# A change to a kernel

A Trainium2 kernel in raw Bass. Each change is traced through the code before it is run; then its result is given, and at the end why.

## The inputs

The reference program's inputs, by name, type and shape:

~~~text
x: float32 [12500, 64]
src: int32 [200000]
dst: int32 [200000]
edge_attr_32: float32 [200000, 32]
edge_weight: float32 [200000]
edge_weight_n2: float32 [200000]
L0_gnn_Wf1: float32 [160, 64]
L0_gnn_bf1: float32 [64]
L0_gnn_Ws1: float32 [160, 64]
L0_gnn_bs1: float32 [64]
L0_gnn_gw1: float32 [64]
L0_gnn_gb1: float32 [64]
L0_gnn_gm1: float32 [64]
L0_gnn_Wf2: float32 [160, 64]
L0_gnn_bf2: float32 [64]
L0_gnn_Ws2: float32 [160, 64]
L0_gnn_bs2: float32 [64]
L0_gnn_gw2: float32 [64]
L0_gnn_gb2: float32 [64]
L0_gnn_gm2: float32 [64]
L1_gnn_W: float32 [64, 64]
L1_gnn_b: float32 [64]
L1_gnn_deg_coeff: float32 [2]
L1_gnn_coeff_param: float32 [3]
L1_gnn_scale_param: float32 [1]
~~~

## The kernel

This version passes the check below. Parts that the changes do not touch are left out, as marked.

~~~python
from contextlib import ExitStack
import numpy as np
import concourse.bass as bass
from concourse import mybir
P = 128
N, E, D, DA = 12500, 200000, 64, 32
TILES = 4
COLS = TILES * P
NT = -(-N // P)
NP = NT * P
GROUPS = 2 * (-(-E // (4 * COLS)))
PAIRS = GROUPS // 2
HALF = GROUPS * COLS
EP = 2 * HALF
SLOTS = 2 * TILES
CH = 7
CHUNKS = NT // CH
CP = CHUNKS // 2
CW = CH * D
SEARCH = 448
SC_COLS = 5
S_COLS = 100
SEARCHES = S_COLS // (2 * SC_COLS)
ACCS = 4
RUNS = SLOTS // ACCS
AROWS = NP + P
PADS_FROM = (N - (P - 1) * NT) * D
ZW = AROWS // P * D // 2
ZI = 49 * D
CLEARS = 2 * ACCS + 1 + EP // P * D // ZI
GATE_MIN = -44.0
EPS = 1e-5
SIM_EPS = 1e-8
SLOPE = 0.01
assert NT % (2 * CH) == 0 and SEARCH * SEARCH == EP and NT + 1 <= S_COLS and N > (P - 1) * NT
ALU = mybir.AluOpType
ACT = mybir.ActivationFunctionType
AX = mybir.AxisListType
# ... lines 39 to 42 left out
class Steps:
    def __init__(self, engine, sem):
        self.engine, self.sem, self.total, self.k, self.at = engine, sem, 0, 0, 0
    def begin(self, trip=0, per=0):
        self.at, self.k = self.total + trip * per, 0
    def end(self, trips=1, per=None):
        assert per is None or per == self.k, (per, self.k)
        self.total += trips * self.k
        self.at, self.k = self.total, 0
    def then(self, instruction):
        self.k += 1
        instruction.then_inc(self.sem, 1)
        self.engine.wait_ge(self.sem, self.at + self.k)
def gnn(nc, x, dst_rows, dst_blocks, dst_prev, block_last, seam_dst, src_g, src_e, dst_e, adj_e, deg_e,
        attr_t, conv, W, b, deg_coeff, coeff_param, scale_param, out):
    with ExitStack() as ctx:
        def sb(name, shape, dt=F32):
            return ctx.enter_context(nc.sbuf_tensor(name, shape, dt))
        def psum(name, shape):
            return ctx.enter_context(nc.psum_tensor(name, shape, F32))
        def sem(name):
            return ctx.enter_context(nc.semaphore(name))
        def two(name):
            return [sem(f"{name}_{i}") for i in range(2)]
        def dram(name, shape, dt=F32):
            return nc.dram_tensor(name, shape, dt).ap()
# ... lines 69 to 79 left out
        before = sb("before", [P, P])
# ... lines 81 to 97 left out
        H = sb("H", [P, NT * D])
        X = sb("X", [P, NT * D])
# ... lines 100 to 104 left out
        tmp = sb("tmp", [P, CW])
# ... lines 106 to 116 left out
        G = sb("G", [P, 2, SLOTS * D])
        xd_t = sb("xd_t", [P, 2, COLS])
        arena = sb("arena", [P, 17600])
        def carve():
            at = [0]
            def tile(*shape, dt=F32):
                n = int(np.prod(shape))
                view = arena[:, at[0]:at[0] + n]
                at[0] += n
                if dt != F32:
                    view = view.bitcast(dt)
                names = "abc"[:len(shape)]
                sizes = dict(zip(names[1:], shape[1:]))
                return view.rearrange(f"p ({' '.join(names)}) -> p {' '.join(names)}", **sizes) if len(shape) > 1 else view
            return tile
# ... lines 132 to 137 left out
        block_of, first, valid = tile(S_COLS), tile(S_COLS), tile(NT)
# ... lines 139 to 156 left out
        put = tile(2, SLOTS * D)
# ... lines 158 to 173 left out
        s_dve = sem("dve_steps")
# ... lines 175 to 183 left out
        s_pnodes = sem("put_nodes_ready")
        s_stage = sem("stage_ready")
        s_scat = sem("node_columns_scattered")
        s_table = two("chunk_stored")
        s_gnodes = sem("get_nodes_ready")
# ... lines 189 to 193 left out
        s_hcopy = sem("h_copied")
# ... lines 195 to 208 left out
        s_out_st = two("result_stored")
        s_idx = two("idx_loaded")
        s_load = two("group_loaded")
        s_attr = two("attr_loaded")
# ... lines 213 to 215 left out
        s_scan = sem("dst_rows_carried")
        s_gt = sem("src_rows_turned")
        s_xs = sem("src_rows_copied")
        s_gates = sem("gates_ready")
        s_fold = sem("gates_clamped")
        s_soft = sem("softplus_ready")
        s_lns = sem("gates_activated")
        s_msg = sem("messages_ready")
        s_sumt = sem("messages_summed")
        s_turned = sem("sums_turned")
        s_sums = sem("sums_copied")
        s_stored = two("sums_stored")
        s_wt = sem("wc_turned")
        s_wc = sem("wc_copied")
        s_sq = sem("squares_ready")
        s_n2 = sem("norm_products_ready")
        s_nn = sem("norm_product_roots")
        s_used = sem("src_rows_used")
        s_srcf = sem("src_float")
        s_srcb = sem("src_spread")
        s_equal = sem("equal_ready")
        s_pidx = sem("put_idx_ready")
        s_wm = sem("weighted_ready")
        s_comb = sem("combined")
        s_put = sem("put_ready")
        s_added = [sem(f"added_{a}") for a in range(ACCS)]
        by_two = [s_bidx, s_pnodes, s_stage, s_gnodes, s_hcopy, s_lnv, s_lnr, s_z, s_zt, s_ztc, s_wh, s_whc,
                  s_fused, s_result, s_injt, s_scan, s_gt, s_xs, s_gates, s_fold, s_soft, s_lns, s_msg,
                  s_sumt, s_turned, s_sums, s_wt, s_wc, s_sq, s_n2, s_nn, s_used, s_srcf, s_srcb,
                  s_equal, s_pidx, s_wm, s_comb, s_put]
        by_sp = [s_table, s_out_st, s_stored]
        def done(rnd, h, buf, back=0):
            return h * 2 + (rnd * GROUPS + buf + 3 - back)
        def cdone(rnd, h, buf, back=0):
            return h * 2 + (rnd * CHUNKS + buf + 3 - back)
        def scattered(rnd, h, buf, column=CH):
            return h * (32 * CH) + 16 * (rnd * NT + buf * CH + column)
        def tabled(rnd, h, back=0):
            return h * 16 + 16 * (rnd * CP + 2 - back)
        def stored(rnd, h, back=0):
            return h * 16 + 16 * (rnd * PAIRS + 2 - back)
        def loaded(layer, h):
            return h * 48 + 48 * (layer * PAIRS + 1)
        def loaded_one(amount, layer, h):
            return h * amount + amount * (layer * PAIRS + 1)
        def gathered(layer, h):
            return h * (16 * SLOTS) + 16 * SLOTS * (layer * PAIRS + 1)
        def added(h, buf, run):
            return h * (32 * RUNS) + 16 * (buf * RUNS + run)
        def put_before(engine, h, buf):
            for a in range(ACCS):
                if not at_start(h):
                    engine.wait_ge(s_added[a], added(h, buf, 0) - 16 * RUNS)
        def at_start(h):
            return isinstance(h, int) and h == 0
        def all_trips(engine, body, trips):
            body(0)
            with engine.Fori(1, trips) as i:
                body(i)
        def chunk(h, buf):
            return ds(h * (2 * CW) + buf * CW, CW)
        def ccols(h, buf):
            return ds(h * (2 * CH) + buf * CH, CH)
        def nodes(ap):
            return ap.rearrange("(p t) f -> p (t f)", p=P)
        def by_node(ap):
            return ap.rearrange("p (c f) -> p c f", f=D)
        def across(ap, n):
            return ap.unsqueeze(1).to_broadcast([P, n, ap.shape[1]])
        def along(ap, n):
            return ap.unsqueeze(2).to_broadcast([P, ap.shape[1], n])
        def turned(ap, j):
            return ap.rearrange("p (q j) -> p q j", j=TILES)[:, :, j]
        def pipeline(engine, *stages, steps=None, per=0):
            def step(i, buf):
                for stage_, lag in stages:
                    h = i + (buf - lag) // 2
                    if not isinstance(h, int) or 0 <= h < PAIRS:
                        stage_(h, (buf - lag) % 2)
            lags = [lag for _, lag in stages]
            head, tail = max(1, -(-max(lags) // 2)), PAIRS - -(min(lags) // 2)
            if steps:
                steps.begin()
            for k in range(2 * head):
                step(k // 2, k % 2)
            if steps:
                steps.end()
            with engine.Fori(head, tail) as i:
                if steps:
                    steps.begin(i - head, per)
                step(i, 0)
                step(i, 1)
            if steps:
                steps.end(tail - head, per)
                steps.begin()
            for k in range(2 * tail, GROUPS + max(lags)):
                step(k // 2, k % 2)
            if steps:
                steps.end()
        block = ctx.enter_context(nc.Block())
        @block.sync
        def _(sp):
            def load(out_, in_, s):
                sp.dma_start(out_, in_).then_inc(s, 16)
            load(last_i, block_last.to_broadcast([P, SEARCH]), s_search)
            load(dst_now, dst_rows, s_search)
# ... lines 322 to 331 left out
            load(coef_in[:, 5:6], scale_param.to_broadcast([P, 1]), s_edges)
            sp.wait_ge(s_same_set, 1)
            load(same_d.rearrange("(p c) -> p c", p=P), same_all[:], s_same)
            sp.wait_ge(s_tiles, 1)
            for layer, (Wf, bf, Ws, bs, gw, gb, gm) in enumerate(conv):
                for k, (w, bias) in enumerate(((Wf, bf), (Ws, bs))):
# ... lines 338 to 346 left out
            load(w_lin[D:D + 1, :], b, s_weights)
            sp.wait_ge(s_same, 16)
            for layer in range(3):
                sp.wait_ge(s_scat, 16 * NT * (layer + 1))
                sp.wait_ge(s_sget, 16 * (layer + 1))
                load(inj_d[1:2, :], seam_get[0:1, :], s_sput)
                sp.wait_ge(s_sput, 16 * (layer + 1))
                def load_idx(h, buf):
                    if not at_start(h):
                        if layer < 2:
                            sp.wait_ge(s_gath[buf], gathered(layer, h - 1))
                        else:
                            sp.wait_ge(s_used, done(0, h, buf, 2))
                    load(idx[:, buf], src_g[:, ds((h * 2 + buf) * SLOTS, SLOTS)], s_idx[buf])
                def load_group(h, buf):
                    g = h * 2 + buf
                    sp.wait_ge(s_scan, done(layer, h, buf, 2))
                    load(inj[:, buf], inj_groups[ds(g, 1)].rearrange("a p c -> p (a c)"), s_load[buf])
                    load_same(same, s_load, g, buf)
                    if layer < 2:
                        sp.wait_ge(s_gates, done(layer, h, buf, 2))
                        load(attr[0:2 * DA, buf], attr_t[ds(g, 1)].rearrange("a k c -> k (a c)"), s_attr[buf])
                def load_same(tile_, s, g, buf):
                    for half in range(2):
                        load(tile_[half * D:(half + 1) * D, buf],
                             same_groups[ds(g + half * GROUPS, 1), :].to_broadcast([D, COLS]), s[buf])
                def load_again(h, buf):
                    sp.wait_ge(s_sumt, done(layer, h, buf, 2))
                    load_same(same_sum, s_same_sum, h * 2 + buf, buf)
                def store_sums(h, buf):
                    g = h * 2 + buf
                    sp.wait_ge(s_sums, done(layer, h, buf))
                    load(sums_groups[ds(g, 1)].rearrange("a p c -> p (a c)"), sums[:, buf], s_stored[buf])
                if layer == 2:
                    load_idx(0, 0)
                    load_idx(0, 1)
                    pipeline(sp, (load_group, 0), (load_idx, -2))
                    break
                load_idx(0, 0)
                load_idx(0, 1)
                pipeline(sp, (load_group, 0), (load_idx, -2), (load_again, 1), (store_sums, 3))
                for buf in range(2):
                    sp.wait_ge(s_stored[buf], stored(layer, PAIRS - 1))
                load(seam_row[:], sums_d[EP - 2:EP - 1, :].to_broadcast([P, D]), s_seam)
                table_out = nodes((h_d, wh_d)[layer])
                with sp.Fori(0, CP) as i:
                    for buf in range(2):
                        sp.wait_ge(s_stage, cdone(layer + 1, i, buf))
                        load(table_out[:, chunk(i, buf)], stage[:, buf], s_table[buf])
                if layer == 0:
                    sp.wait_ge(s_hcopy, cdone(0, CP - 1, 1))
                    load(H[P - 1:P, PADS_FROM:NT * D], zeros[0:1, 0:NT * D - PADS_FROM], s_pads)
            for a in range(ACCS):
                sp.wait_ge(s_added[a], 16 * GROUPS * RUNS)
            with sp.Fori(0, CP) as i:
                for buf in range(2):
                    sp.wait_ge(s_fused, cdone(0, i, buf, 2))
                    for a in range(ACCS):
                        load(fin[:, buf, a], nodes(acc_d[a][0:NP])[:, chunk(i, buf)], s_fin[buf])
                for buf in range(2):
                    sp.wait_ge(s_result, cdone(0, i, buf))
                    load(nodes(out)[:, chunk(i, buf)], z[:, buf], s_out_st[buf])
            for buf in range(2):
                sp.wait_ge(s_out_st[buf], 16 * (CP + 1))
        @block.gpsimd
        def _(pool):
            pool.memset(ident[:], 0.0).then_inc(s_pool, 1)
            pool.memset(before[:], 1.0).then_inc(s_pool, 1)
            pool.wait_ge(s_pool, 2)
            pool.affine_select(out=ident[:], in_=ident[:], compare_op=ALU.not_equal, fill=1.0, base=0,
                               pattern=[[-1, P]], channel_multiplier=1).then_inc(s_pool, 1)
            pool.affine_select(out=before[:], in_=before[:], compare_op=ALU.is_gt, fill=0.0, base=0,
                               pattern=[[-1, P]], channel_multiplier=1).then_inc(s_pool, 1)
            pool.iota(node_id_i[:], pattern=[[1, S_COLS]], base=0, channel_multiplier=NT).then_inc(s_pool, 1)
            pool.iota(drop_i[:, 0:1], pattern=[[1, 1]], base=EP, channel_multiplier=1).then_inc(s_pool, 1)
            pool.iota(drop_i[:, 1:2], pattern=[[1, 1]], base=NP, channel_multiplier=1).then_inc(s_pool, 1)
            def wait(s, value):
                pool.wait_ge(s, value)
                pool.sem_inc(s_ptick, 1)
            def gather(out_, table_in, index, s):
                pool.indirect_dma_start(out_, None, table_in, bass.IndirectOffsetOnAxis(ap=index, axis=0)).then_inc(s, 16)
            with pool.Fori(0, SEARCHES) as i:
                for buf in range(2):
                    wait(s_bidx, cdone(0, i, buf))
                    for c in range(SC_COLS):
                        gather(block_rows[:, buf, c], dst_blocks, block_idx[:, buf, c:c + 1], s_rows[buf])
            for layer in range(3):
                if layer == 0:
                    pool.wait_ge(s_cleared, 16 * CLEARS)
                def put_rows(h):
                    for buf in range(2):
                        wait(s_pnodes, cdone(layer, h, buf))
                        wait(s_stage, cdone(layer, h, buf))
                        for c in range(CH):
                            if layer or buf or c or not at_start(h):
                                wait(s_scat, scattered(layer, h, buf, c))
                            pool.indirect_dma_start(
                                inj_d, bass.IndirectOffsetOnAxis(ap=put_nodes[:, buf, c:c + 1], axis=0),
                                stage[:, buf, c * D:(c + 1) * D], None).then_inc(s_scat, 16)
                all_trips(pool, put_rows, CP)
                table_in = (x, h_d, wh_d)[layer]
                if layer:
                    for buf in range(2):
                        pool.wait_ge(s_table[buf], tabled(layer - 1, CP - 1))
                else:
                    pool.wait_ge(s_edges, 16 * 8)
                if layer:
                    pool.wait_ge(s_sput, 16 * layer)
                gather(seam_get[:], table_in, seam_idx[:], s_sget)
                def gather_group(h, buf):
                    wait(s_idx[buf], h * 16 + 16 * (layer * PAIRS + 1))
                    if layer < 2:
                        wait(s_gt, done(layer, h, buf, 2))
                    else:
                        wait(s_used, done(0, h, buf, 2))
                    for k in range(SLOTS):
                        gather(G[:, buf, k * D:(k + 1) * D], table_in, idx[:, buf, k:k + 1], s_gath[buf])
                def add_group(h, buf):
                    wait(s_pidx, done(0, h, buf))
                    wait(s_put, done(0, h, buf))
                    for k in range(SLOTS):
                        a = k % ACCS
                        if k >= ACCS or buf or not at_start(h):
                            wait(s_added[a], added(h, buf, k // ACCS))
                        pool.indirect_dma_start(
                            acc_d[a], bass.IndirectOffsetOnAxis(ap=put_idx[:, buf, k:k + 1], axis=0),
                            put[:, buf, k * D:(k + 1) * D], None, compute_op=ALU.add).then_inc(s_added[a], 16)
                if layer == 2:
                    pipeline(pool, (gather_group, 0), (add_group, 2))
                    break
                with pool.Fori(0, PAIRS) as i:
                    for buf in range(2):
                        gather_group(i, buf)
                for buf in range(2):
                    pool.wait_ge(s_stored[buf], stored(layer, PAIRS - 1))
                with pool.Fori(0, CP) as i:
                    for buf in range(2):
                        wait(s_gnodes, cdone(layer, i, buf))
                        for c in range(CH):
                            gather(agg[:, buf, c * D:(c + 1) * D], sums_d, get_nodes[:, buf, c:c + 1], s_agg[buf])
        @block.tensor
        def _(pe):
            pe.wait_ge(s_pool, 7)
            pe.wait_ge(s_weights, 16 * (2 * 19 + 2))
            def turn_inj(layer, h, buf):
                pe.wait_ge(s_load[buf], loaded(layer, h))
                pe.wait_ge(s_scan, done(layer, h, buf, 1))
                for j in range(TILES):
                    mm = pe.transpose(turned(ps_inj, j), inj[:, buf, j * P:(j + 1) * P], ident[:])
                mm.then_inc(s_injt, 1)
            for layer in range(2):
                def turn_rows(h, buf):
                    turn_inj(layer, h, buf)
                    pe.wait_ge(s_gath[buf], gathered(layer, h))
                    pe.wait_ge(s_xs, done(layer, h, buf, 1))
                    for j in range(TILES):
                        mm = pe.transpose(turned(ps_g, j), G[:, buf, j * P:(j + 1) * P], ident[:])
                    mm.then_inc(s_gt, 1)
                def products(h, buf):
                    pe.wait_ge(s_soft, done(layer, h, buf, 2))
                    pe.wait_ge(s_attr[buf], loaded_one(16, layer, h))
                    for k in range(2):
                        pe.matmul(ps_gv[:, buf, k], w_attr[:, layer, k], attr[:, buf], start=True, stop=False)
                    pe.wait_ge(s_xs, done(layer, h, buf))
                    for k in range(2):
                        pe.matmul(ps_gv[:, buf, k], w_src[:, layer, k], xs_t[:, buf], start=False, stop=False)
                    pe.wait_ge(s_scan, done(layer, h, buf))
                    for k in range(2):
                        mm = pe.matmul(ps_gv[:, buf, k], w_dst[:, layer, k], xd_t[:, buf], start=False, stop=True)
                    mm.then_inc(s_gates, 1)
                def turn_sums(h, buf):
                    pe.wait_ge(s_sumt, done(layer, h, buf))
                    pe.wait_ge(s_sums, done(layer, h, buf, 1))
                    for j in range(TILES):
                        mm = pe.transpose(ps_out[:, j * P:(j + 1) * P], turned(sum_t[:, buf], j), ident[:])
                    mm.then_inc(s_turned, 1)
                pipeline(pe, (turn_rows, 0), (products, 1), (turn_sums, 2))
                pe.wait_ge(s_part, 2 * layer + 1)
                pe.matmul(ps_out[:, 0:CW], ones[:], total[:], start=True, stop=True).then_inc(s_tot, 1)
                pe.wait_ge(s_part, 2 * layer + 2)
                pe.matmul(ps_out[:, 0:D], ones[:], stat[:, 2], start=True, stop=True).then_inc(s_tot, 1)
            with pe.Fori(0, CP) as i:
                for buf in range(2):
                    pe.wait_ge(s_z, cdone(0, i, buf))
                    pe.wait_ge(s_ztc, cdone(0, i, buf, 1))
                    pe.sem_inc(s_petick, 1)
                    for c in range(CH):
                        mm = pe.transpose(ps_gv[0:D, 0, c // TILES, c % TILES * P:(c % TILES + 1) * P],
                                          z[:, buf, c * D:(c + 1) * D], ident[:])
                    mm.then_inc(s_zt, 1)
                    pe.wait_ge(s_ztc, cdone(0, i, buf))
                    pe.wait_ge(s_whc, cdone(0, i, buf, 1))
                    for c in range(CH):
                        mm = pe.matmul(ps_out[:, c * D:(c + 1) * D], x2_t[:, buf, c * P:(c + 1) * P], w_lin[:],
                                       start=True, stop=True)
                    mm.then_inc(s_wh, 1)
            spread = ps_gv.rearrange("p b k (t e) -> p b (k t) e", e=P)
            with pe.Fori(0, PAIRS) as i:
                for buf in range(2):
                    turn_inj(2, i, buf)
# ... lines 547 to 557 left out
                    pe.wait_ge(s_wm, done(0, i, buf))
                    pe.wait_ge(s_put, done(0, i, buf, 1))
                    for k in range(SLOTS):
                        mm = pe.matmul(ps_out[:, k * D:(k + 1) * D], equal[:, k], w_msg[:, k], start=True, stop=True)
                    mm.then_inc(s_comb, 1)
        @block.scalar
        def _(act):
            steps = Steps(act, s_act)
            act.wait_ge(s_zeros, 1)
            for a in range(ACCS):
                rows_a = acc_d[a].rearrange("(p r) f -> p (r f)", p=P)
                for k in range(2):
# ... lines 570 to 572 left out
            with act.Fori(0, EP // P * D // ZI) as i:
                act.dma_start(inj_rows[:, ds(i * ZI, ZI)], zeros[:, 0:ZI]).then_inc(s_cleared, 16)
            def wait(s, value):
                act.wait_ge(s, value)
                act.sem_inc(s_atick, 1)
# ... lines 578 to 585 left out
            for layer in range(2):
                def copy_rows(h, buf):
                    act.wait_ge(s_gt, done(layer, h, buf))
                    act.wait_ge(s_gates, done(layer, h, buf, 2))
                    nc.scalar.copy(xs_t[:, buf], ps_g[:]).then_inc(s_xs, 1)
                def gates(h, buf):
                    act.wait_ge(s_gates, done(layer, h, buf))
                    act.wait_ge(s_msg, done(layer, h, buf, 2))
                    steps.then(nc.scalar.activation(gv[:, buf, 1], ps_gv[:, buf, 1], ACT.Abs))
                    act.wait_ge(s_fold, done(layer, h, buf))
                    both = gv[:, buf].rearrange("p k c -> p (k c)")
                    steps.then(nc.scalar.activation(both, both, ACT.Exp, scale=-1.0))
                    steps.then(nc.scalar.activation(both, both, ACT.Ln, bias=1.0))
                    nc.scalar.activation(both[:, 0:COLS], both[:, 0:COLS], ACT.Exp, scale=-1.0).then_inc(s_lns, 1)
                def copy_sums(h, buf):
                    act.wait_ge(s_turned, done(layer, h, buf))
                    act.wait_ge(s_stored[buf], stored(layer, h, 1))
                    nc.scalar.copy(sums[:, buf], ps_out[:]).then_inc(s_sums, 1)
                nc.scalar.preload_act_table_set("natural_log_exp_and_others")
                pipeline(act, (copy_rows, 0), (gates, 1), (copy_sums, 2), steps=steps, per=6)
                act.wait_ge(s_var, layer + 1)
                nc.scalar.activation(stat[:, 4], stat[:, 4], ACT.Sqrt).then_inc(s_std, 1)
                if layer == 0:
                    with act.Fori(0, CP) as i:
                        for buf in range(2):
                            wait(s_stage, cdone(1, i, buf))
                            nc.scalar.copy(H[:, chunk(i, buf)], stage[:, buf]).then_inc(s_hcopy, 1)
                    continue
                with act.Fori(0, CP) as i:
                    for buf in range(2):
                        act.wait_ge(s_lnv, cdone(0, i, buf))
                        nc.scalar.activation(small[:, buf, 2], small[:, buf, 2], ACT.Sqrt).then_inc(s_lnr, 1)
                        wait(s_z, cdone(0, i, buf))
                        nc.scalar.copy(H[:, chunk(i, buf)], z[:, buf]).then_inc(s_hcopy, 1)
                        act.wait_ge(s_zt, cdone(0, i, buf))
                        act.wait_ge(s_wh, cdone(0, i, buf, 2))
                        for k, n in ((0, TILES * P), (1, (CH - TILES) * P)):
                            c = nc.scalar.copy(x2_t[0:D, buf, k * COLS:k * COLS + n], ps_gv[0:D, 0, k, 0:n])
                        c.then_inc(s_ztc, 1)
                        act.wait_ge(s_wh, cdone(0, i, buf))
                        act.wait_ge(s_scat, scattered(2, i, buf - 1))
                        act.wait_ge(s_table[buf], tabled(1, i, 1))
                        nc.scalar.copy(stage[:, buf], ps_out[:, 0:CW]).then_inc(s_stage, 1)
                        nc.scalar.copy(X[:, chunk(i, buf)], ps_out[:, 0:CW]).then_inc(s_whc, 1)
            def last_layer(i):
                for buf in range(2):
                    act.wait_ge(s_wt, done(0, i, buf))
                    act.wait_ge(s_wm, done(0, i, buf, 2))
                    nc.scalar.copy(wc[:, buf], ps_g[:]).then_inc(s_wc, 1)
                    act.wait_ge(s_n2, done(0, i, buf, 1))
                    nc.scalar.activation(sq[:, 0:SLOTS * D], ps_g[:], ACT.Square)
                    act.wait_ge(s_gath[buf], gathered(2, i))
                    nc.scalar.activation(sq[:, SLOTS * D:], G[:, buf], ACT.Square).then_inc(s_sq, 1)
                    act.wait_ge(s_n2, done(0, i, buf))
                    nc.scalar.activation(dots[:, 3], dots[:, 3], ACT.Sqrt).then_inc(s_nn, 1)
                    act.wait_ge(s_comb, done(0, i, buf))
                    put_before(act, i, buf)
                    nc.scalar.copy(put[:, buf], ps_out[:]).then_inc(s_put, 1)
            all_trips(act, last_layer, PAIRS)
            with act.Fori(0, CP) as i:
                for buf in range(2):
                    act.wait_ge(s_lnv, cdone(1, i, buf))
                    nc.scalar.activation(small[:, buf, 2], small[:, buf, 2], ACT.Sqrt).then_inc(s_lnr, 1)
        @block.vector
        def _(dve):
# ... lines 651 to 674 left out
            def find_block(h, buf):
                at = ds(h * (2 * SC_COLS) + buf * SC_COLS, SC_COLS)
                then(v.tensor_scalar(search[:, buf, 0], node_id[:, at], 0.0, None, ALU.add))
                for c in range(SC_COLS):
                    then(v.tensor_scalar(junk, last_f, search[:, buf, 0, c:c + 1], 0.0, ALU.is_lt, ALU.add,
                                         accum_out=search[:, buf, 1, c:c + 1]))
                then(v.tensor_scalar(search[:, buf, 2], search[:, buf, 1], float(SEARCH - 1), None, ALU.min))
                v.tensor_scalar(block_idx[:, buf], search[:, buf, 2], 0.0, None, ALU.add).then_inc(s_bidx, 1)
            def find_edge(h, buf):
                dve.wait_ge(s_rows[buf], h * (16 * SC_COLS) + 16 * SC_COLS)
                for c in range(SC_COLS):
                    then(v.tensor_scalar(junk, block_rows[:, buf, c], search[:, buf, 0, c:c + 1], 0.0, ALU.is_lt,
                                         ALU.add, accum_out=search[:, buf, 1, c:c + 1]))
                then(v.scalar_tensor_tensor(first[:, ds(h * (2 * SC_COLS) + buf * SC_COLS, SC_COLS)], search[:, buf, 2],
                                            float(SEARCH), search[:, buf, 1], ALU.mult, ALU.add))
            def lagged(now, later, trips, per):
# ... lines 691 to 706 left out
            steps.begin()
            f, e = first[:, 0:NT], first[:, 1:NT + 1]
            then(v.tensor_tensor(valid, e, f, ALU.is_gt))
            then(v.scalar_tensor_tensor(valid, node_id[:, 0:NT], float(N), valid, ALU.is_lt, ALU.mult))
            row = squares[:, 0:NT]
            then(v.tensor_scalar(row, f, float(HALF), float(EP - 1), ALU.is_ge, ALU.mult))
            then(v.scalar_tensor_tensor(row, f, 2.0, row, ALU.mult, ALU.subtract))
            then(v.scalar_tensor_tensor(first_idx[:], row, drop[:, 0:1], valid, ALU.subtract, ALU.mult))
            then(v.tensor_scalar(first_idx[:], first_idx[:], drop[:, 0:1], None, ALU.add))
            then(v.tensor_scalar(row, e, float(HALF), float(EP - 1), ALU.is_gt, ALU.mult))
            then(v.scalar_tensor_tensor(row, e, 2.0, row, ALU.mult, ALU.subtract))
            then(v.scalar_tensor_tensor(last_idx[:], row, float(EP + 2), valid, ALU.subtract, ALU.mult))
            then(v.tensor_scalar(last_idx[:], last_idx[:], float(EP), None, ALU.add))
            then(v.tensor_scalar(seam[:], f, float(HALF), None, ALU.is_lt))
            then(v.scalar_tensor_tensor(seam[:], e, float(HALF), seam[:], ALU.is_gt, ALU.mult))
            dve.wait_ge(s_edges, 16 * 8)
            then(v.tensor_scalar(deg, deg, coef_in[:, 0:1], coef_in[:, 1:2], ALU.mult, ALU.add))
            then(v.scalar_tensor_tensor(deg_tmp, deg, -1.0, deg, ALU.mult, ALU.min))
            then(v.tensor_reduce(coef[:, 4:5], coef_in[:, 2:5], AX.X, ALU.max))
            then(v.tensor_scalar(coef[:, 0:3], coef_in[:, 2:5], coef[:, 4:5], None, ALU.subtract))
            v.scalar_tensor_tensor(coef[:, 3:4], coef_in[:, 5:6], -1.0, coef_in[:, 5:6], ALU.mult,
                                   ALU.min).then_inc(s_deg, 1)
            steps.end()
            dve.wait_ge(s_nodes, 32)
            def stage_idx(rnd, h, buf):
                if rnd or not at_start(h):
                    dve.wait_ge(s_scat, scattered(rnd, h, buf - 1))
                v.tensor_scalar(put_nodes[:, buf], first_idx[:, ccols(h, buf)], 0.0, None,
                                ALU.add).then_inc(s_pnodes, 1)
            def stage_x(h):
                for buf in range(2):
                    stage_idx(0, h, buf)
                    v.tensor_scalar(stage[:, buf], X[:, chunk(h, buf)], 1.0, None, ALU.mult).then_inc(s_stage, 1)
            all_trips(dve, stage_x, CP)
            steps.begin()
            dve.wait_ge(s_dega, 1)
            then(v.scalar_tensor_tensor(deg, deg, 0.0, deg_tmp, ALU.max, ALU.add))
            then(v.tensor_tensor(deg_tmp, src_i, dst_i, ALU.not_equal))
            then(v.tensor_tensor(weight[:], weight[:], deg, ALU.mult))
            then(v.tensor_tensor(weight[:], weight[:], deg_tmp, ALU.mult))
            then(v.scalar_tensor_tensor(coef[:, 5:6], coef_in[:, 5:6], 0.0, coef[:, 3:4], ALU.max, ALU.add))
            then(v.tensor_reduce(coef[:, 6:7], coef[:, 0:3], AX.X, ALU.add))
            then(v.reciprocal(coef[:, 7:8], coef[:, 6:7]))
            then(v.tensor_tensor(coef[:, 7:8], coef[:, 7:8], coef[:, 5:6], ALU.mult))
            then(v.tensor_scalar(coef[:, 8:11], coef[:, 0:3], coef[:, 7:8], None, ALU.mult))
            then(v.memset(sum_t[:, 1, COLS - 1:COLS], 0.0))
            dve.sem_inc(s_setup, 1)
            steps.end()
            def carry_dst(layer, h, buf):
                dve.wait_ge(s_injt, done(layer, h, buf))
                dve.wait_ge(s_load[buf], loaded(layer, h))
                if layer < 2:
                    dve.wait_ge(s_gates, done(layer, h, buf, 2))
                else:
                    dve.wait_ge(s_wt, done(0, h, buf, 2))
                dve.wait_ge(s_scan, done(layer, h, buf, 1))
                v.tensor_tensor_scan(xd_t[:, buf], same[:, buf], ps_inj[:], xd_t[:, 1 - buf, COLS - 1:COLS],
                                     ALU.mult, ALU.add).then_inc(s_scan, 1)
            def layer_norm(t, rnd, h, buf):
                m = small[:, buf]
                then(v.tensor_reduce(m[:, 0], by_node(t), AX.X, ALU.add))
                then(v.tensor_scalar(m[:, 1], m[:, 0], -1.0 / D, None, ALU.mult))
                then(v.tensor_tensor(t, by_node(t), along(m[:, 1], D), ALU.add))
                then(v.tensor_tensor(tmp[:], t, t, ALU.mult))
                then(v.tensor_reduce(m[:, 3], by_node(tmp[:]), AX.X, ALU.add))
                v.tensor_scalar(m[:, 2], m[:, 3], 1.0 / D, EPS, ALU.mult, ALU.add).then_inc(s_lnv, 1)
                dve.wait_ge(s_lnr, cdone(rnd, h, buf))
                then(v.reciprocal(m[:, 4], m[:, 2]))
                return v.tensor_tensor(t, by_node(t), along(m[:, 4], D), ALU.mult)
            for layer in range(2):
                def carry(h, buf):
                    carry_dst(layer, h, buf)
                def fold(h, buf):
                    dve.wait_ge(s_gates, done(layer, h, buf))
                    v.tensor_scalar(gv[:, buf, 0], ps_gv[:, buf, 0], GATE_MIN, None, ALU.max).then_inc(s_fold, 1)
                def messages(h, buf):
                    dve.wait_ge(s_lns, done(layer, h, buf))
                    v.scalar_tensor_tensor(soft, ps_gv[:, buf, 1], 0.0, gv[:, buf, 1], ALU.max,
                                           ALU.add).then_inc(s_soft, 1)
                    dve.wait_ge(s_soft, done(layer, h, buf))
                    v.tensor_tensor(msg, gv[:, buf, 0], soft, ALU.mult).then_inc(s_msg, 1)
                    dve.wait_ge(s_msg, done(layer, h, buf))
                    dve.wait_ge(s_turned, done(layer, h, buf, 2))
                    dve.wait_ge(s_sumt, done(layer, h, buf, 1))
                    dve.wait_ge(s_same_sum[buf], loaded_one(32, layer, h))
                    v.tensor_tensor_scan(sum_t[:, buf], same_sum[:, buf], msg, sum_t[:, 1 - buf, COLS - 1:COLS],
                                         ALU.mult, ALU.add).then_inc(s_sumt, 1)
                pipeline(dve, (carry, 0), (messages, 2), (fold, 1))
                def stage_get(h, buf):
                    v.tensor_scalar(get_nodes[:, buf], last_idx[:, ccols(h, buf)], 0.0, None,
                                    ALU.add).then_inc(s_gnodes, 1)
                def add_sums(h, buf):
                    hc = H[:, chunk(h, buf)]
                    then(v.tensor_tensor(by_node(tmp[:]), along(seam[:, ccols(h, buf)], D),
                                         across(seam_row[:], CH), ALU.mult))
                    dve.wait_ge(s_agg[buf], h * (16 * CH) + 16 * CH * (layer * CP + 1))
                    then(v.tensor_tensor(hc, hc, agg[:, buf], ALU.add))
                    then(v.tensor_tensor(hc, hc, tmp[:], ALU.add))
                    then(v.tensor_tensor(total[:], total[:], hc, ALU.add))
# ... lines 806 to 829 left out
                                ALU.add).then_inc(s_part, 1)
                dve.wait_ge(s_tot, 2 * layer + 2)
                then(v.tensor_tensor(stat[:, 3], stat[:, 1], stat[:, 1], ALU.mult))
                then(v.scalar_tensor_tensor(stat[:, 3], stat[:, 3], float(N - NP), ps_out[:, 0:D], ALU.mult, ALU.add))
                v.tensor_scalar(stat[:, 4], stat[:, 3], 1.0 / N, EPS, ALU.mult, ALU.add).then_inc(s_var, 1)
                dve.wait_ge(s_std, layer + 1)
                then(v.reciprocal(stat[:, 5], stat[:, 4]))
                then(v.tensor_tensor(stat[:, 6], stat[:, 5], norm_w[:, layer, 0], ALU.mult))
                steps.end()
                with dve.Fori(0, CP) as i:
                    steps.begin(i, 4 if layer == 0 else 20)
                    for buf in range(2):
                        hc = H[:, chunk(i, buf)]
                        stage_idx(layer + 1, i, buf)
                        then(v.tensor_tensor(by_node(tmp[:]), by_node(hc), across(stat[:, 6], CH), ALU.mult))
                        then(v.tensor_tensor(by_node(tmp[:]), by_node(tmp[:]), across(norm_w[:, layer, 1], CH), ALU.add))
                        if layer == 0:
                            dve.wait_ge(s_table[buf], tabled(0, i, 1))
                            dve.wait_ge(s_hcopy, cdone(0, i, buf, 2))
                            v.scalar_tensor_tensor(stage[:, buf], tmp[:], SLOPE, tmp[:], ALU.mult,
                                                   ALU.max).then_inc(s_stage, 1)
                            continue
                        dve.wait_ge(s_zt, cdone(0, i, buf, 2))
                        dve.wait_ge(s_hcopy, cdone(1, i, buf, 2))
                        then(v.scalar_tensor_tensor(z[:, buf], tmp[:], SLOPE, tmp[:], ALU.mult, ALU.max))
                        then(v.tensor_tensor(z[:, buf], z[:, buf], X[:, chunk(i, buf)], ALU.add))
                        layer_norm(z[:, buf], 0, i, buf).then_inc(s_z, 1)
                steps.end(CP, 4 if layer == 0 else 20)
            drop_node, src_all = drop[:, 1:2], src_f
            def last_layer(i):
                for buf in range(2):
                    carry_dst(2, i, buf)
                    dve.wait_ge(s_idx[buf], i * 16 + 16 * (2 * PAIRS + 1))
                    dve.wait_ge(s_srcb, done(0, i, buf, 2))
                    v.tensor_copy(src_f[:, buf], idx[:, buf]).then_inc(s_srcf, 1)
                    dve.wait_ge(s_srcf, done(0, i, buf))
                    dve.wait_ge(s_srcb, done(0, i, buf))
                    dve.wait_ge(s_comb, done(0, i, buf, 1))
                    v.tensor_tensor(equal, ps_gv[:, buf].rearrange("p k (t e) -> p (k t) e", e=P),
                                    along(src_f[:, buf], P), ALU.is_equal).then_inc(s_equal, 1)
                    dve.wait_ge(s_equal, done(0, i, buf))
                    then(v.tensor_tensor(earlier, equal, across(before[:], SLOTS), ALU.mult))
                    then(v.tensor_reduce(dots[:, 6], earlier, AX.X, ALU.add))
                    then(v.tensor_scalar(dots[:, 7], src_f[:, buf], drop_node, None, ALU.subtract))
                    then(v.scalar_tensor_tensor(dots[:, 8], dots[:, 6], 0.0, dots[:, 7], ALU.is_equal, ALU.mult))
                    put_before(dve, i, buf)
                    v.tensor_scalar(put_idx[:, buf], dots[:, 8], drop_node, None, ALU.add).then_inc(s_pidx, 1)
                    dve.wait_ge(s_wc, done(0, i, buf))
                    dve.wait_ge(s_gath[buf], gathered(2, i))
                    then(v.tensor_tensor(prod, G[:, buf], wc[:, buf], ALU.mult))
                    then(v.tensor_reduce(dots[:, 0], by_node(prod), AX.X, ALU.add))
                    dve.wait_ge(s_sq, done(0, i, buf))
                    v.tensor_reduce(dots[:, 1:3].rearrange("p a k -> p (a k)"), by_node(sq), AX.X, ALU.add).then_inc(s_used, 1)
                    dve.wait_ge(s_used, done(0, i, buf))
                    then(v.tensor_tensor(dots[:, 4], dots[:, 1], dots[:, 2], ALU.mult))
                    v.tensor_scalar(dots[:, 3], dots[:, 4], SIM_EPS * SIM_EPS, None, ALU.max).then_inc(s_n2, 1)
                    dve.wait_ge(s_nn, done(0, i, buf))
                    then(v.reciprocal(dots[:, 5], dots[:, 3]))
# ... lines 888 to 896 left out
            steps.end()
            with dve.Fori(1, PAIRS) as i:
                steps.begin(i - 1, 26)
                last_layer(i)
            steps.end(PAIRS - 1, 26)
            with dve.Fori(0, CP) as i:
                steps.begin(i, 20)
                for buf in range(2):
                    part = [fin[:, buf, a] for a in range(ACCS)]
                    t = z[:, buf]
                    dve.wait_ge(s_fin[buf], i * (16 * ACCS) + 16 * ACCS)
                    dve.wait_ge(s_out_st[buf], i * 16 + 16)
                    then(v.tensor_tensor(t, part[0], part[1], ALU.add))
                    then(v.tensor_tensor(t, t, part[2], ALU.add))
                    v.tensor_tensor(t, t, part[3], ALU.add).then_inc(s_fused, 1)
                    dve.wait_ge(s_fused, cdone(0, i, buf))
                    then(v.scalar_tensor_tensor(t, X[:, chunk(i, buf)], coef[:, 10:11], t, ALU.mult, ALU.add))
                    then(v.tensor_tensor(t, t, H[:, chunk(i, buf)], ALU.add))
                    layer_norm(t, 1, i, buf).then_inc(s_result, 1)
                steps.end(CP, 20)
_OUT = (N, D)
def kernel(**inputs):
# ... lines 919 to 921 left out
    def edges(w, fill):
        padded = np.full((EP,) + w.shape[1:], fill, w.dtype)
        padded[:E] = w
        return padded
    def by_slot(w):
        return np.ascontiguousarray(w.reshape(2, GROUPS, P, TILES).transpose(2, 1, 3, 0).reshape(P, -1))
# ... lines 928 to 940 left out
    for layer in (1, 2):
# ... lines 942 to 949 left out
    ap = {k: nc.dram_tensor(f"in_{k}", w.shape, mybir.dt.from_np(w.dtype), kind="ExternalInput").ap()
          for k, w in arrays.items()}
    out = nc.dram_tensor("out", [NP, D], F32, kind="ExternalOutput").ap()
# ... lines 953 to 959 left out
~~~

## The check

Each version is built for the chip and then run in the instruction-level simulator with its race detector on. The run must end, and the outputs must be finite and agree with the reference within bounds. A version can fail by a data race, a semaphore race, a deadlock, NaN or inf, wrong values, a read of memory that it has not written, or a refusal by the build. The simulator fills memory that was never written with NaN and refuses most reads of bytes that still belong to an earlier tile.

## Change 1, to the kernel above

~~~diff
--- before.py
+++ after.py
@@ -238,7 +238,7 @@
         s_wm = sem("weighted_ready")
         s_comb = sem("combined")
         s_put = sem("put_ready")
-        s_added = [sem(f"added_{a}") for a in range(ACCS)]
+        s_added = sem("added")
         by_two = [s_bidx, s_pnodes, s_stage, s_gnodes, s_hcopy, s_lnv, s_lnr, s_z, s_zt, s_ztc, s_wh, s_whc,
                   s_fused, s_result, s_injt, s_scan, s_gt, s_xs, s_gates, s_fold, s_soft, s_lns, s_msg,
                   s_sumt, s_turned, s_sums, s_wt, s_wc, s_sq, s_n2, s_nn, s_used, s_srcf, s_srcb,
@@ -261,11 +261,10 @@
         def gathered(layer, h):
             return h * (16 * SLOTS) + 16 * SLOTS * (layer * PAIRS + 1)
         def added(h, buf, run):
-            return h * (32 * RUNS) + 16 * (buf * RUNS + run)
+            return h * (32 * SLOTS) + 16 * (buf * SLOTS + run * ACCS)
         def put_before(engine, h, buf):
-            for a in range(ACCS):
-                if not at_start(h):
-                    engine.wait_ge(s_added[a], added(h, buf, 0) - 16 * RUNS)
+            if not at_start(h):
+                engine.wait_ge(s_added, added(h, buf, 0) - 16 * SLOTS)
         def at_start(h):
             return isinstance(h, int) and h == 0
         def all_trips(engine, body, trips):
@@ -396,8 +395,7 @@
                 if layer == 0:
                     sp.wait_ge(s_hcopy, cdone(0, CP - 1, 1))
                     load(H[P - 1:P, PADS_FROM:NT * D], zeros[0:1, 0:NT * D - PADS_FROM], s_pads)
-            for a in range(ACCS):
-                sp.wait_ge(s_added[a], 16 * GROUPS * RUNS)
+            sp.wait_ge(s_added, 16 * GROUPS * SLOTS)
             with sp.Fori(0, CP) as i:
                 for buf in range(2):
                     sp.wait_ge(s_fused, cdone(0, i, buf, 2))
@@ -453,26 +451,32 @@
                 if layer:
                     pool.wait_ge(s_sput, 16 * layer)
                 gather(seam_get[:], table_in, seam_idx[:], s_sget)
-                def gather_group(h, buf):
-                    wait(s_idx[buf], h * 16 + 16 * (layer * PAIRS + 1))
-                    if layer < 2:
-                        wait(s_gt, done(layer, h, buf, 2))
-                    else:
-                        wait(s_used, done(0, h, buf, 2))
-                    for k in range(SLOTS):
+                def gather_group(h, buf, first=0, to=SLOTS):
+                    if first == 0:
+                        wait(s_idx[buf], h * 16 + 16 * (layer * PAIRS + 1))
+                        if layer < 2:
+                            wait(s_gt, done(layer, h, buf, 2))
+                        else:
+                            wait(s_used, done(0, h, buf, 2))
+                    for k in range(first, to):
                         gather(G[:, buf, k * D:(k + 1) * D], table_in, idx[:, buf, k:k + 1], s_gath[buf])
-                def add_group(h, buf):
-                    wait(s_pidx, done(0, h, buf))
-                    wait(s_put, done(0, h, buf))
-                    for k in range(SLOTS):
-                        a = k % ACCS
-                        if k >= ACCS or buf or not at_start(h):
-                            wait(s_added[a], added(h, buf, k // ACCS))
+                def add_run(h, buf, run):
+                    if run == 0:
+                        wait(s_pidx, done(0, h, buf))
+                        wait(s_put, done(0, h, buf))
+                    if run or buf or not at_start(h):
+                        wait(s_added, added(h, buf, run))
+                    for a in range(ACCS):
+                        k = run * ACCS + a
                         pool.indirect_dma_start(
                             acc_d[a], bass.IndirectOffsetOnAxis(ap=put_idx[:, buf, k:k + 1], axis=0),
-                            put[:, buf, k * D:(k + 1) * D], None, compute_op=ALU.add).then_inc(s_added[a], 16)
+                            put[:, buf, k * D:(k + 1) * D], None, compute_op=ALU.add).then_inc(s_added, 16)
                 if layer == 2:
-                    pipeline(pool, (gather_group, 0), (add_group, 2))
+                    stages = []
+                    for r in range(RUNS):
+                        stages.append((lambda h, buf, r=r: gather_group(h, buf, r * ACCS, (r + 1) * ACCS), 0))
+                        stages.append((lambda h, buf, r=r: add_run(h, buf, r), 2))
+                    pipeline(pool, *stages)
                     break
                 with pool.Fori(0, PAIRS) as i:
                     for buf in range(2):
@@ -623,7 +627,7 @@
                             c = nc.scalar.copy(x2_t[0:D, buf, k * COLS:k * COLS + n], ps_gv[0:D, 0, k, 0:n])
                         c.then_inc(s_ztc, 1)
                         act.wait_ge(s_wh, cdone(0, i, buf))
-                        act.wait_ge(s_scat, scattered(2, i, buf - 1))
+                        act.wait_ge(s_scat, scattered(2, i, buf - 2))
                         act.wait_ge(s_table[buf], tabled(1, i, 1))
                         nc.scalar.copy(stage[:, buf], ps_out[:, 0:CW]).then_inc(s_stage, 1)
                         nc.scalar.copy(X[:, chunk(i, buf)], ps_out[:, 0:CW]).then_inc(s_whc, 1)
@@ -730,7 +734,7 @@
             dve.wait_ge(s_nodes, 32)
             def stage_idx(rnd, h, buf):
                 if rnd or not at_start(h):
-                    dve.wait_ge(s_scat, scattered(rnd, h, buf - 1))
+                    dve.wait_ge(s_scat, scattered(rnd, h, buf - 2))
                 v.tensor_scalar(put_nodes[:, buf], first_idx[:, ccols(h, buf)], 0.0, None,
                                 ALU.add).then_inc(s_pnodes, 1)
             def stage_x(h):
@@ -848,6 +852,7 @@
                             dve.wait_ge(s_hcopy, cdone(0, i, buf, 2))
                             v.scalar_tensor_tensor(stage[:, buf], tmp[:], SLOPE, tmp[:], ALU.mult,
                                                    ALU.max).then_inc(s_stage, 1)
+                            dve.wait_ge(s_stage, cdone(1, i, buf))
                             continue
                         dve.wait_ge(s_zt, cdone(0, i, buf, 2))
                         dve.wait_ge(s_hcopy, cdone(1, i, buf, 2))
~~~

### Trace

1. Hunks in order.
 - `s_added` goes from four semaphores to one.
 - `added` and `put_before` count all SLOTS adds of a group on it.
 - The SP wait before the `fin` loads becomes `16 * GROUPS * SLOTS`.
 - `gather_group` gains a slot range. `add_group` becomes `add_run` (four adds, one per `acc_d[a]`). Layer 2's pool pipeline interleaves halves: G, idx, put, put_idx.
 - Act's wait before writing `stage[:, buf]` in round 2 uses `buf - 2`.
 - `stage_idx` (put_nodes, and stage behind it) uses `buf - 2`.
 - DVE gains `dve.wait_ge(s_stage, cdone(1, i, buf))` in the layer 0 branch.
 - Partly or wholly unseen: parts of kernel, `lagged`, `last_layer`. The verdict does not rest on them.

2. Constants: COLS = 512, GROUPS = 2·98 = 196, PAIRS = 98, SLOTS = 8, RUNS = 2, NT = 98, CHUNKS = 14, CP = 7.

3. Counts on `s_added`. With g = 2h + buf, `added` = 256h + 16(8·buf + 4·run) = 128g + 64·run. Group 0 run 0 has no wait or waits for 0, run 1 waits for 64, group 1 run 0 for 128. Group 100 waits for 12800, then 12864; group 195 for 24960, then 25024. Each add adds 16, so every wait equals the sum of all adds issued before it. The final 16·196·8 = 25088 is the full total. `s_gath` already reaches 128·294 = 37632, so the new total is not the largest count in use.

4. Can a partial sum satisfy a wait? The Trainium skill warns that DMAs in flight sharing one semaphore can fill each other's count. Up to four adds now share it. A wait for 128g + 64·run can be reached only if every earlier add posted its full 16, because the next run is issued only behind that wait. The shared semaphore is therefore read only at full totals.

5. Is the accumulate hazard kept closed? Two accumulating DMAs on the same bytes need a wait between them. Inside a run the targets are `acc_d[0]` to `acc_d[3]`, one each. The next touch of `acc_d[a]` is the next run, behind the full count.

6. `put_before` waits for 128g − 128 = 128(g − 1), all adds of groups 0 to g−2. For h = 1, buf 0 that is 128, group 0 done; for h = 1, buf 1 it is 256, groups 0 and 1. Adds of group g−1 cannot contribute early, since pool issues them only after 128(g−1). The old bytes of `put[:, buf]` and `put_idx[:, buf]`, read by group g−2, are free. For h = 0 nothing older exists.

7. Pipeline shape: lags are [0, 2, 0, 2], head 1, tail 98. Prologue k = 0, 1 runs both gather halves; the adds have h = −1 and are skipped. In `Fori(1, 98)` the order is gather slots 0–3 of g, add run 0 of g−2, gather slots 4–7 of g, add run 1 of g−2. The tail k = 196, 197 skips the gathers (h = 98) and adds h = 97. Each of the 196 groups is gathered and added once. `r=r` binds the lambda value, and the parameter `first` shadows nothing used inside.

8. Deadlock? The second gather half of g now stands behind `wait(s_put, done(0, h, buf))` of g−2. That put needs comb, wc, sq and `gathered` of g−2, all issued two steps earlier, plus adds of groups up to g−4, issued by step g−2. DVE's `put_before` for g needs the adds of g−2, which step g issues needing nothing of g but its index load. The `s_used` wait at the head of gather g needs only g−2. No cycle appears.

9. Second half without its own waits: the `s_idx` and `s_used` waits sit in the same queue before it. `idx[:, buf]` is reloaded only after `s_used` of the same group, which DVE raises after `gathered(2, i)`, the full 128 per group. Both halves are covered.

10. `scattered(rnd, h, buf - 2)` = 224h + 16(98·rnd + 7(buf − 1)), that is 112(g − 1) within a round: chunks 0 to g−2 done. At rnd 0, h = 1, buf 0 it gives 112, chunk 0; at rnd 1, h = 0, buf 0 it gives 1568 − 112 = 1456, chunks 0 to 12 of round 0; at rnd 2, h = 6, buf 1 it gives 1344 + 3136 = 4480, through chunk 11. The previous user of `stage[:, buf]` and `put_nodes[:, buf]` is chunk g−2. Pool waits for every prior scatter before each one, so no other mix reaches those counts.

11. What else did the stricter wait order? In round 1 it implied that the previous `stage` write, which reads `tmp`, had finished, since pool waits on `s_stage` before scattering. Without it the next chunk's `tmp` write could overtake that read; the skill says DRAIN is no visibility fence. The added wait has value 2i + 14 + buf + 3, exactly two initial counts, 14 from round 0 and 2i + buf + 1 here. It closes this, and `steps` still counts 4 per trip because a wait is not a step.

12. Round 2 on DVE: the final `layer_norm` op, raising `s_z`, has no wait behind it. It reads `z[:, buf]` and `small[:, buf]`, not `tmp`; the last `tmp` reader is the reduce inside `then`. The next chunk uses the other `z` and `small` halves. The return to the same half stands behind `s_zt` and `s_hcopy` of two chunks back. Closed.

13. Round 0: `stage_x` reads X and writes stage without `tmp`, so adjacent chunks touch different halves. Its same-half rewrite is ordered through `s_scat`.

14. Act in round 2: the stage write also keeps `tabled(1, i, 1)`, the previous store of that half. `ps_out` is guarded by `s_whc` one back, `ps_gv` by `s_ztc`, and `x2_t` by `s_wh` two back; none used `s_scat`. Round 1 keeps `s_table` and `s_hcopy` for the other stage readers.

15. Leaving round 2: DVE may exit earlier, but `carry_dst(2, 0, 0)` needs `s_injt`, hence the SP load behind `s_scat` ≥ 16·98·3 = 4704, hence all stage writes. Early exit reaches no shared buffer.

16. Weighing: no fault found. The riskiest new access is DVE's rewrite of `tmp` for the next layer 0 chunk, closed by `dve.wait_ge(s_stage, cdone(1, i, buf))`; next is the shared `s_added`, closed by waits at full totals. The forecast is a pass.

Verdict before the run: it passes the check (chance of passing: 88 in 100).

### Result

The version passed the check.

## Why change 1 passed

A near version failed with a data race:

~~~text
RaceCondition: Single-core race (core 0)
WRITE(tmp) without proper synchronization with prior op READ(tmp) which is DVE instruction #1412, but this WRITE is only synchronized with DVE instructions through #1411.
Prior Instruction I-3493 : DVE TensorScalarPtr wait:S[h_copied]>=R[DVE_tmp_3490] out=[dt.float32@stage_set:[[896, 128], [1, 448]]] in=[dt.float32@tmp_set:[[448, 128], [1, 448]], 0.01, dt.float32@tmp_set:[[448, 128], [1, 448]]] op0=AluOpType.mult reverse0=False op1=AluOpType.max reverse1=False apply_transpose=False is_tensor_scalar_addr=False is_scalar_tensor_tensor=True is_tensor_tensor_scan=False negate_second_output=False  update:S[stage_ready]++1
[cut]
~~~

From that version to this one:

~~~diff
--- before.py
+++ after.py
@@ -853,4 +853,5 @@
                             v.scalar_tensor_tensor(stage[:, buf], tmp[:], SLOPE, tmp[:], ALU.mult,
                                                    ALU.max).then_inc(s_stage, 1)
+                            dve.wait_ge(s_stage, cdone(1, i, buf))
                             continue
                         dve.wait_ge(s_zt, cdone(0, i, buf, 2))
~~~

The easiest place to break is `tmp` in the layer 0 branch. `tmp` has one copy, while `stage` and `put_nodes` have two. The last reader of `tmp` there is the `scalar_tensor_tensor` that writes `stage[:, buf]`. It raises `s_stage` and is not wrapped in `then`.

Before the change, `scattered(rnd, h, buf - 1)` in `stage_idx` held DVE until the previous chunk was scattered. Pool scatters only after `s_stage`, so that wait also covered the `tmp` read. With `buf - 2` it proves only the chunk two back.

The near version's message shows the gap: the prior READ(tmp) is #1412, I-3493, writing `stage_set` with `update:S[stage_ready]++1`, and the WRITE is synchronized only through #1411. The message does not name the write; likely it is the next chunk's `tensor_tensor` into `tmp`.

The only line that differs, `dve.wait_ge(s_stage, cdone(1, i, buf))`, waits for 2i + buf + 17: two initial counts, 14 from round 0 and 2i + buf + 1 here. The deciding rule, a DVE access must be synchronized with the completion of the earlier DVE instruction it conflicts with, comes from the message. The Vector page supports it for read-after-write, saying DRAIN does not make that safe; this case is write-after-read.

The shared `s_added` holds because every Pool wait on it equals the full total of adds issued before it, and `put_before` waits for a total that Pool itself waits for before it issues more adds.

The trace in hindsight. The forecast was right. Step 11 decided it: it found the completion that the old `buf - 1` wait had implied for `tmp` and the new line that restores it. The near version's race confirms that this line is needed. Recounted: 12800 and 12864 for group 100, 25088 in all, 1456 and 4480 on `s_scat`, 4704 for three rounds, 37632 on each `s_gath`. The pass agrees with steps 3 to 9 on `s_added` and the interleaved pipeline, for the simulator only; a chip was not run. One part of step 11 rested on left-out lines: the two initial counts of `s_stage` are inferred from its place in `by_two` and the `+ 3` in `cdone`, since the lines that raise them are not printed.

To carry over. When a cross-engine wait is loosened from one chunk back to two because its named buffers are doubled, list the single-copy scratch buffers it also ordered, such as `tmp`, and find the completion wait that now covers their last read.
